# A change to a kernel

A Trainium2 kernel in raw Bass. Each change is traced through the code before it is run; then its result is given, and at the end why.

## The inputs

From the reference program:

~~~python
kernel_name = 'mk_conv_attn_hybrid_d4_conv_nhwc768_r4_2fae20'
~~~

The reference program's inputs, by name, type and shape:

~~~text
x: float32 [4, 16, 16, 192]
L0_conv_in_proj_w: float32 [192, 192]
L0_conv_conv_w: float32 [96, 1, 3, 3]
L0_conv_conv_b: float32 [96]
L0_conv_x_proj_w: float32 [4, 44, 96]
L0_conv_dt_projs_w: float32 [4, 96, 12]
L0_conv_dt_projs_b: float32 [4, 96]
L0_conv_A_logs: float32 [384, 16]
L0_conv_Ds: float32 [384]
L0_conv_out_norm_g: float32 [96]
L0_conv_out_norm_b: float32 [96]
L0_conv_out_proj_w: float32 [192, 96]
L1_conv_w_qkv: float32 [192, 576]
L1_conv_w_out: float32 [192, 192]
L2_attn_w_qkv: float32 [576, 192]
L2_attn_b_qkv: float32 [576]
L2_attn_w_proj: float32 [192, 192]
L2_attn_b_proj: float32 [192]
L2_attn_w_fc1: float32 [768, 192]
L2_attn_b_fc1: float32 [768]
L2_attn_w_fc2: float32 [192, 768]
L2_attn_b_fc2: float32 [192]
L2_attn_g1: float32 [192]
L2_attn_beta1: float32 [192]
L2_attn_g2: float32 [192]
L2_attn_beta2: float32 [192]
L2_attn_scales: float32 [13]
L2_ffn_gate_w: float32 [16, 192]
L2_ffn_w1: float32 [16, 512, 192]
L2_ffn_w2: float32 [16, 192, 512]
L2_ffn_w3: float32 [16, 512, 192]
L2_ffn_sw1: float32 [1024, 192]
L2_ffn_sw2: float32 [192, 1024]
L2_ffn_sw3: float32 [1024, 192]
L3_attn_w_qkv: float32 [192, 576]
L3_attn_b_qkv: float32 [576]
L3_attn_w_out: float32 [192, 192]
L3_attn_b_out: float32 [192]
L3_ffn_Wr: float32 [8, 192]
L3_ffn_Wi: float32 [8, 768, 192]
L3_ffn_bi: float32 [8, 768]
L3_ffn_Wo: float32 [8, 192, 768]
L3_ffn_bo: float32 [8, 192]
~~~

## The kernel

This version passes the check below. Parts that the changes do not touch are left out, as marked.

~~~python
import concourse.bass as bass
from concourse import mybir
from contextlib import ExitStack
import math
F32 = mybir.dt.float32
BF16 = mybir.dt.bfloat16
F16 = mybir.dt.float16
I16 = mybir.dt.int16
I32 = mybir.dt.int32
U32 = mybir.dt.uint32
ALU = mybir.AluOpType
ACT = mybir.ActivationFunctionType
# ... lines 13 to 21 left out
NT = T // P
# ... lines 23 to 175 left out
        S = lambda n: ctx.sem(f"l1_{n}")
# ... lines 177 to 211 left out
        before = inner.sb("before_f", [P, P])
# ... lines 213 to 271 left out
                v.tensor_copy(const["before"][:, :], before[:, :]).then_inc(constants, 1)
# ... lines 273 to 345 left out
        which = lambda n: ORDER[n // NG]
# ... lines 347 to 614 left out
def neighbour_layer(nc, K, X, D):
    with ExitStack() as stack:
# ... lines 617 to 642 left out
        S = lambda n: ctx.sem(f"l2_{n}")
        loaded, masked, x_turned, x_sb, cleared = S("loaded"), S("masked"), S("x_turned"), S("x_sb"), S("cleared")
        proj, high, split, v_proj, v_sb = S("proj"), S("high"), S("split"), S("v_proj"), S("v_sb")
        picked, picked_act, picked_vec = S("picked"), S("picked_act"), S("picked_vec")
# ... lines 647 to 660 left out
        with nc.Block() as block:
# ... lines 662 to 685 left out
            def _(v):
# ... lines 687 to 693 left out
                def take(u):
# ... lines 695 to 697 left out
                    v.wait_ge(picked, u + 1)
# ... lines 699 to 763 left out
            def _(act):
# ... lines 765 to 773 left out
                def take(u):
# ... lines 775 to 777 left out
                    act.wait_ge(picked, u + 1)
# ... lines 779 to 825 left out
            def _(pe):
# ... lines 827 to 844 left out
                def pick(u):
# ... lines 846 to 856 left out
                    pe.matmul(out, picks[:, col + 1, :], lo[:, src, span], start=False, stop=True).then_inc(picked, 1)
# ... lines 858 to 1018 left out
        S = lambda n: ctx.sem(f"l3_{n}")
# ... lines 1020 to 1474 left out
XW = 3 * P
# ... lines 1476 to 1481 left out
def expert_layer(nc, K, X, D, ln, pre, use, routed, tiles, gated, R, out=None):
# ... lines 1483 to 1493 left out
        sets = 1
    FIRST = len(plan)
    ROUTED = routed + OVER
    plan += [Block("routed", n, sets + n) for n in range(ROUTED)]
    sets += ROUTED
    if gated:
        plan += [Block("shared", q, sets) for q in range(4)]
        sets += 1
    STEPS = len(plan)
    def source(w):
        if gated and w in (0, sets - 1):
            return routed + (w > 0), None
        n = w - (1 if gated else 0)
        return (n, None) if n < routed else (None, n - routed)
    begins = [min(b for b in range(STEPS) if plan[b].wset == w) for w in range(sets)]
    ends = [max(b for b in range(STEPS) if plan[b].wset == w) for w in range(sets)]
    NST = 4
    DIRECT = 0 if gated else 3
    EARLY = (FIRST if gated else DIRECT) * PAIRS
    with ExitStack() as stack:
        ctx = Ctx(nc, stack)
        U = ctx.sb(f"{pre}_U", [P, NT, C])
        U16 = ctx.sb(f"{pre}_U16", [P, NT, XW], F16)
        xd = ctx.sb(f"{pre}_xd", [P, 4, PARTS_X, BS], F16)
        ga_f = ctx.sb(f"{pre}_ga_f", [CA, routed])
        gb_f = ctx.sb(f"{pre}_gb_f", [2 * CB, routed])
        ga = ctx.sb(f"{pre}_ga", [CA, 2, routed], F16)
        gb = ctx.sb(f"{pre}_gb", [2 * CB, 2, routed], F16)
        iota = ctx.sb(f"{pre}_iota", [P, routed])
        first = ctx.sb(f"{pre}_first", [P, routed])
        slots1 = None if gated else ctx.sb(f"{pre}_slots1", [P, BS], F16)
        seat = ctx.sb(f"{pre}_seat", [P, NT, routed])
        hot = None if gated else ctx.sb(f"{pre}_hot", [P, 2, NT, BS], F16)
        lg = ctx.sb(f"{pre}_lg", [P, NT, routed])
        mx = ctx.sb(f"{pre}_mx", [P, NT])
        best = ctx.sb(f"{pre}_best", [P, NT, 8])
        besti = ctx.sb(f"{pre}_besti", [P, NT, 8], U32)
        bestf = ctx.sb(f"{pre}_bestf", [P, NT, 8])
        wts = ctx.sb(f"{pre}_wts", [P, NT, 2])
        pick = ctx.sb(f"{pre}_pick", [P, 2, NT, routed])
        both = ctx.sb(f"{pre}_both", [P, NT, routed], BF16)
        comb = ctx.sb(f"{pre}_comb", [P, NT, routed])
        more = ctx.sb(f"{pre}_more", [P, routed])
        upto = ctx.sb(f"{pre}_upto", [P, routed])
        ones16 = ctx.sb(f"{pre}_ones", [P, routed])
        jump = ctx.sb(f"{pre}_jump", [P, routed])
        place = ctx.sb(f"{pre}_place", [P, NT, routed])
        tmp = ctx.sb(f"{pre}_tmp", [P, 2, NT, routed])
        slotf = ctx.sb(f"{pre}_slotf", [P, 2, NT])
        slot = ctx.sb(f"{pre}_slot", [P, 2 * NT], U32)
        past = ctx.sb(f"{pre}_past", [P, OVER, routed])
        whof = ctx.sb(f"{pre}_whof", [P, OVER])
        who = ctx.sb(f"{pre}_who", [P, OVER], I32)
        st_a = [ctx.sb(f"{pre}_sta{a}", [CA, NU]) for a in range(NST)]
        st_b = [ctx.sb(f"{pre}_stb{a}", [2 * CB, NU]) for a in range(NST)]
        st_d = [ctx.sb(f"{pre}_std{a}", [P, ND]) for a in range(NST)]
        wa_hi = [ctx.sb(f"{pre}_wa_hi{a}", [CA, NU], F16) for a in range(2)]
        wa_lo = [ctx.sb(f"{pre}_wa_lo{a}", [CA, NU], F16) for a in range(2)]
        wb_hi = [ctx.sb(f"{pre}_wb_hi{a}", [2 * CB, NU], F16) for a in range(2)]
        wb_lo = [ctx.sb(f"{pre}_wb_lo{a}", [2 * CB, NU], F16) for a in range(2)]
        wd_hi = [ctx.sb(f"{pre}_wd_hi{a}", [P, ND], F16) for a in range(2)]
        wd_lo = [ctx.sb(f"{pre}_wd_lo{a}", [P, ND], F16) for a in range(2)]
        bias = ctx.sb(f"{pre}_bias", [P, 4, tiles])
        xg = [ctx.sb(f"{pre}_xg{a}", [P, 2, XW], F16) for a in range(3)]
        xt = [ctx.sb(f"{pre}_xt{a}", [P, PARTS_X, BS], F16) for a in range(2)]
        act_out = ctx.sb(f"{pre}_act", [P, 3, BANK])
        h32 = ctx.sb(f"{pre}_h32", [P, 3, BANK])
        h_hi = ctx.sb(f"{pre}_h_hi", [P, 2, PAIRS, BANK], F16)
        h_lo = ctx.sb(f"{pre}_h_lo", [P, 2, PAIRS, BANK], F16)
        o_sb = ctx.sb(f"{pre}_o", [P, 2, 2, C])
        got = ctx.sb(f"{pre}_got", [P, NT, 2, C])
        bo = ctx.sb(f"{pre}_bo", [routed, C])
        combT = ctx.sb(f"{pre}_combT", [routed, T])
        ps = ctx.ps(f"ps_{pre}", [P, 8, BANK])
        half_bank = lambda n: ps[:, n, 0:PARTS_X * P].bitcast(F16)
        S = lambda n: ctx.sem(f"{pre}_{n}")
        loaded, gate_hi, gate_sb = S("loaded"), S("gate_hi"), S("gate_sb")
        w_in = [S(f"w_in{a}") for a in range(NST)]
        b_in = [S(f"b_in{a}") for a in range(4)]
        x_in = [S(f"x_in{a}") for a in range(3)]
        stored = [S(f"stored{a}") for a in range(2)]
        row_hi, row_lo, dense_turned, dense_sb = S("row_hi"), S("row_lo"), S("dense_turned"), S("dense_sb")
        logits, route, route_act, top = S("logits"), S("route"), S("route_act"), S("top")
        picked, ranked, placed, scattered = S("picked"), S("ranked"), S("placed"), S("scattered")
        comb_turned, comb_sb, bias_ps, bias_added = S("comb_turned"), S("comb_sb"), S("bias_ps"), S("bias_added")
        hi_ab, hi_d, lo_ab, lo_d = S("hi_ab"), S("hi_d"), S("lo_ab"), S("lo_d")
        early_high = S("early_high")
        turned, turned_sb, up, activated, h_full, h_high, h_done, down, taken, added = (
            S("turned"), S("turned_sb"), S("up"), S("activated"), S("h_full"), S("h_high"), S("h_done"), S("down"),
            S("taken"), S("added"))
        gathered = [S(f"gathered{t}") for t in range(NT)]
        combined, out_done = S("combined"), S("out_done")
        hot_ready = S("hot_ready")
        counts = ps[:, 5, 0:routed] if gated else ps[:, 6, NR:NR + routed]
        LOADS = 64 if gated else 96
        WD = 4
        shared_before = lambda b: sum(p.kind == "shared" for p in plan[:b])
        routed_before = lambda b: sum(p.kind == "routed" for p in plan[:b])
        with nc.Block() as block:
            @block.sync
            def _(sync):
                def load(w):
                    a = w % NST
                    if w >= NST:
                        sync.wait_ge(lo_ab, 2 * (w - NST + 1))
                        sync.wait_ge(lo_d, w - NST + 1)
                    expert, late = source(w)
                    if late is None:
                        rows = lambda n: slice(expert * n, (expert + 1) * n)
                    else:
                        if late == 0:
                            sync.wait_ge(placed, 2)
                        pick_up = sync.value_load(who[0:1, late:late + 1], min_val=0, max_val=routed - 1)
                        rows = lambda n: ds(pick_up * n, n)
                    sync.dma_start(st_a[a][:, :], D[f"{pre}_ua"][rows(CA), :]).then_inc(w_in[a], 16)
                    for half in range(2):
                        sync.dma_start(st_b[a][half * CB:(half + 1) * CB, :], D[f"{pre}_ub"][rows(CB), :]).then_inc(w_in[a], 16)
                    sync.dma_start(st_d[a][:, :], D[f"{pre}_dn"][rows(P), :]).then_inc(w_in[a], 16)
                    if not gated:
                        if w >= 4:
                            sync.wait_ge(activated, tiles * (w - 3))
                        sync.dma_start(bias[:, w % 4, :], D[f"{pre}_b"][rows(P), :]).then_inc(b_in[w % 4], 16)
                def load_rows(n):
                    if n == DIRECT:
                        sync.wait_ge(scattered, 16 * 2 * NT)
                    if n >= DIRECT + 3:
                        sync.wait_ge(turned, n - 2)
                    sync.dma_start(xg[n % 3][:, :, :], K["scratch_x"][n * BS:(n + 1) * BS, :].rearrange("(i p) c -> p i c", p=P)
                                   ).then_inc(x_in[n % 3], 16)
                def store(n):
                    sync.wait_ge(taken, n + 1)
                    sync.dma_start(K["scratch_y"][n * BS:(n + 1) * BS, :].rearrange("(i p) c -> p i c", p=P),
                                   o_sb[:, n % 2, :, :]).then_inc(stored[n % 2], 16)
                for dst, src in ((ga_f, f"{pre}_ga"), (gb_f, f"{pre}_gb"), (iota, "iota"), (first, "first")):
                    sync.dma_start(dst[:], D[src][:, 0:dst.shape[1]]).then_inc(loaded, 16)
                if not gated:
                    sync.dma_start(bo[:, :], D[f"{pre}_bo"]).then_inc(loaded, 16)
                    sync.dma_start(slots1[:, :], D["slots1"]).then_inc(loaded, 16)
                for w in range(NST):
                    load(w)
                clear_last(sync, K)
                ahead = NST
                for b in range(-2, STEPS + 2):
                    while ahead < sets and begins[ahead - NST] <= b - 1:
                        load(ahead)
                        ahead += 1
                    if 0 <= b + 2 < STEPS and plan[b + 2].kind == "routed" and plan[b + 2].arg >= DIRECT:
                        load_rows(plan[b + 2].arg)
                    if 0 <= b - 2 < STEPS and plan[b - 2].kind == "routed":
                        store(plan[b - 2].arg)
                        if plan[b - 2].arg == ROUTED - 1:
                            for n in range(2):
                                R.load(sync, D, n)
                if out is not None:
                    for t in range(NT):
                        sync.wait_ge(combined, min(2 * t + 3, 2 * NT))
                        sync.dma_start(out[t * P:(t + 1) * P, :], X[:, t, :]).then_inc(out_done, 16)
                    sync.wait_ge(out_done, 16 * NT)
            @block.gpsimd
            def _(pool):
                def high(k):
                    b, q = divmod(k, PAIRS)
                    if gated:
                        pool.wait_ge(h_full, k + 1)
                    else:
                        pool.wait_ge(activated, 2 * k + 2)
                    if b >= 2 and q == 0:
                        pool.wait_ge(down, b - 1)
                    src = h32[:, k % 3, :] if gated else act_out[:, k % 3, :]
                    pool.tensor_copy(h_hi[:, b % 2, q, :], src).then_inc(h_high, 1)
                def scatter(n):
                    j, t = divmod(n, NT)
                    if n == 0:
                        pool.wait_ge(K["scratch_clear"], 16)
# ... lines 1668 to 1673 stand in the diff
                def gather(t, j):
                    if t == 0 and j == 0:
                        for n in range(2):
                            pool.wait_ge(stored[n], 16 * ((ROUTED + 1 - n) // 2))
                    pool.indirect_dma_start(out=got[:, t, j, :], out_offset=None, in_=K["scratch_y"][:, :],
                                            in_offset=bass.IndirectOffsetOnAxis(ap=slot[:, j * NT + t:j * NT + t + 1], axis=0)
                                            ).then_inc(gathered[t], 16)
                moved = 0
                back = 0
                for k in range(EARLY, STEPS * PAIRS):
                    while moved < 2 * NT:
                        scatter(moved)
                        moved += 1
                    while gated and k >= (STEPS - 1) * PAIRS and back < 3 * (k + 1 - (STEPS - 1) * PAIRS):
                        gather(back // 2, back % 2)
                        back += 1
                    high(k)
                while back < 2 * NT:
                    gather(back // 2, back % 2)
                    back += 1
            @block.vector
            def _(v):
                step = Chain(v, route)
                ln.vector(v, use, X, U, 1e-5)
                for n in range(2):
                    at = slice(n * NT // 2, (n + 1) * NT // 2)
                    v.wait_ge(row_hi, 2 * n + 1)
                    v.scalar_tensor_tensor(U16[:, at, CA:2 * CA], U[:, at, 0:CA], XS, U16[:, at, 0:CA], ALU.mult, ALU.subtract).then_inc(row_lo, 1)
                    v.wait_ge(row_hi, 2 * n + 2)
                    v.scalar_tensor_tensor(U16[:, at, C + CA:2 * C], U[:, at, CA:C], XS, U16[:, at, 2 * CA:C + CA], ALU.mult, ALU.subtract).then_inc(row_lo, 1)
                v.wait_ge(gate_hi, 2)
                v.scalar_tensor_tensor(ga[:, 1, :], ga_f[:, :], WS, ga[:, 0, :], ALU.mult, ALU.subtract).then_inc(gate_sb, 1)
                v.scalar_tensor_tensor(gb[:, 1, :], gb_f[:, :], WS, gb[:, 0, :], ALU.mult, ALU.subtract).then_inc(gate_sb, 1)
                for q in (1, 3):
                    v.wait_ge(dense_turned, q + 1)
                    v.tensor_copy(xd[:, q, :, :].rearrange("p a t -> p (a t)"), half_bank(q)).then_inc(dense_sb, 1)
                def split_up(w):
                    a = w % 2
                    v.wait_ge(hi_ab, 2 * w + 1)
                    v.scalar_tensor_tensor(wa_lo[a][:, :], st_a[w % NST][:, :], WS, wa_hi[a][:, :], ALU.mult, ALU.subtract).then_inc(lo_ab, 1)
                    v.wait_ge(hi_ab, 2 * w + 2)
                    v.scalar_tensor_tensor(wb_lo[a][:, :], st_b[w % NST][:, :], WS, wb_hi[a][:, :], ALU.mult, ALU.subtract).then_inc(lo_ab, 1)
                def split_down(w):
                    a = w % 2
                    v.wait_ge(hi_d, w + 1)
                    v.scalar_tensor_tensor(wd_lo[a][:, :], st_d[w % NST][:, :], WS, wd_hi[a][:, :], ALU.mult, ALU.subtract).then_inc(lo_d, 1)
                def gate(k):
                    v.wait_ge(activated, k + 1)
                    if k >= 3:
                        v.wait_ge(h_done, k - 2)
                    v.scalar_tensor_tensor(h32[:, k % 3, :], ps[:, 2 * (k % 2) + 1, :], UNIT, act_out[:, k % 3, :],
                                           ALU.mult, ALU.mult).then_inc(h_full, 1)
                def low(k):
                    b, q = divmod(k, PAIRS)
                    if k < EARLY:
                        v.wait_ge(early_high, k + 1)
                    else:
                        v.wait_ge(h_high, k + 1 - EARLY)
                    src = h32[:, k % 3, :] if gated else act_out[:, k % 3, :]
                    v.tensor_tensor(h_lo[:, b % 2, q, :], src, h_hi[:, b % 2, q, :], ALU.subtract).then_inc(h_done, 1)
                def take_shared(b):
                    q = plan[b].arg
                    n = shared_before(b)
                    v.wait_ge(down, b + 1)
                    if n >= 4:
                        v.wait_ge(added, n - 3)
                    v.scalar_tensor_tensor(X[:, 2 * q:2 * q + 2, :], ps[:, 6 + b % 2, :].rearrange("p (i c) -> p i c", i=2)[:, :, 0:C],
                                           1 / WS, X[:, 2 * q:2 * q + 2, :], ALU.mult, ALU.add).then_inc(added, 1)
                split_up(0)
                v.wait_ge(logits, 1)
                lp = ps[:, 6, 0:NR].rearrange("p (t e) -> p t e", t=NT)
                spread = lambda a: a.unsqueeze(2).broadcast_to([P, NT, routed])
                if gated:
                    step(v.tensor_reduce(mx[:, :], lp, AX.X, ALU.max))
                    step(v.tensor_tensor(lg[:], lp, spread(mx[:, :]), ALU.subtract))
                    v.wait_ge(route_act, 1)
                    step(v.tensor_reduce(mx[:, :], lg[:], AX.X, ALU.add))
                    step(v.reciprocal(mx[:, :], mx[:, :]))
                    step(v.tensor_tensor(lg[:], lg[:], spread(mx[:, :]), ALU.mult))
                else:
                    step(v.tensor_scalar(lg[:], lp, UNIT, None, ALU.mult))
                for t in range(NT):
                    v.max(best[:, t, :], lg[:, t, :]).then_inc(top, 1)
# ... lines 1757 to 1765 left out
                v.tensor_tensor(both[:], pick[:, 0, :, :], pick[:, 1, :, :], ALU.add).then_inc(picked, 1)
# ... lines 1767 to 1779 left out
                v.wait_ge(ranked, 1)
# ... lines 1781 to 1801 left out
                v.tensor_copy(slot[:, :], slotf[:].rearrange("p j t -> p (j t)")).then_inc(placed, 1)
# ... lines 1803 to 1805 left out
                v.wait_ge(placed, 1)
                v.tensor_scalar(who[:, :], whof[:, :], float(routed - 1), None, ALU.min).then_inc(placed, 1)
# ... lines 1808 to 1832 left out
                if not gated:
                    step(v.tensor_tensor(comb[:], pick[:, 0, :, :], wts[:, :, 0:1].broadcast_to([P, NT, routed]), ALU.mult))
                    step(v.tensor_tensor(tmp[:, 0, :, :], pick[:, 1, :, :], wts[:, :, 1:2].broadcast_to([P, NT, routed]), ALU.mult))
                    v.tensor_tensor(comb[:], comb[:], tmp[:, 0, :, :], ALU.add).then_inc(picked, 1)
# ... lines 1837 to 1856 left out
            def _(act):
# ... lines 1858 to 1874 left out
                for n in range(2):
                    at = slice(n * NT // 2, (n + 1) * NT // 2)
                    ln.done(act, use, (n + 1) * NT // 2 - 1)
                    act.activation(U16[:, at, 0:CA], U[:, at, 0:CA], ACT.Copy, scale=XS).then_inc(row_hi, 1)
                    act.activation(U16[:, at, 2 * CA:C + CA], U[:, at, CA:C], ACT.Copy, scale=XS).then_inc(row_hi, 1)
# ... lines 1880 to 1942 left out
            def _(pe):
                for q in range(4):
                    pe.wait_ge(row_lo, 2 * (q // 2 + 1))
                    pe.wait_ge(row_hi, 2 * (q // 2 + 1))
                    for part in range(PARTS_X):
                        for i in range(2):
                            mm = pe.transpose(half_bank(q)[:, part * BS + i * P:part * BS + (i + 1) * P],
                                              U16[:, 2 * q + i, part * P:(part + 1) * P], K["identh"][:, :])
# ... lines 1951 to 1963 left out
                def turn(b):
                    n = plan[b].arg
                    if n < DIRECT:
                        pe.wait_ge(hot_ready, NT * (n + 1))
                        pe.wait_ge(turned_sb, n)
                        for part in range(PARTS_X):
                            out = ps[:, 4 + part // 2, (part % 2) * BS:(part % 2 + 1) * BS]
                            for t in range(NT):
                                mm = pe.matmul(out, U16[:, t, part * P:(part + 1) * P], hot[:, n % 2, t, :], start=(t == 0), stop=(t == NT - 1))
# ... lines 1973 to 2028 left out
                def rank():
                    pe.wait_ge(picked, 1)
# ... lines 2031 to 2038 left out
                    mm.then_inc(ranked, 1)
# ... lines 2040 to 2044 left out
                for b in range(STEPS):
                    if b or not gated:
                        up_block(b)
                    if b == 2 and gated:
                        pe.wait_ge(placed, 2)
# ... lines 2050 to 2054 left out
                if not gated:
                    pe.wait_ge(picked, 2)
# ... lines 2057 to 2096 left out
    def load(self, sync, D, w):
        if w >= 5:
            sync.wait_ge(self.lo_done, {5: 3, 6: 6, 7: 18}[w])
        a, b, d = self.raw(w)
        sync.dma_start(a, D["g_ua"][w * CA:(w + 1) * CA, :]).then_inc(self.w_in[w], 16)
        for half in range(2):
            sync.dma_start(b[half * CB:(half + 1) * CB, :], D["g_ub"][w * CB:(w + 1) * CB, :]).then_inc(self.w_in[w], 16)
        sync.dma_start(d, D["g_dn"][w * P:(w + 1) * P, :]).then_inc(self.w_in[w], 16)
    def parts(self, n):
        w, i = divmod(n, 3)
        hi, lo = (self.dn[:, w, k, :] if i == 2 else self.up[:, w, 2 * i + k, :] for k in range(2))
        return self.raw(w)[i], hi, lo
    def high(self, act, n):
        w, i = divmod(n, 3)
        src, hi, lo = self.parts(n)
        act.wait_ge(self.w_in[w], 64)
        if w >= 5:
            act.wait_ge(self.lo_done, 3 * (9 - w) + 3)
        act.activation(hi, src, ACT.Copy, scale=WS).then_inc(self.hi_done, 1)
    def low(self, v, n):
        src, hi, lo = self.parts(n)
        v.wait_ge(self.hi_done, n + 1)
        v.scalar_tensor_tensor(lo, src, WS, hi, ALU.mult, ALU.subtract).then_inc(self.lo_done, 1)
def last_layer(nc, K, X, D, ln, use, R, out):
    NR = NT * GE
    UNIT = 1 / (XS * WS)
    EARLY = 2 * G_DIRECT
    with ExitStack() as stack:
        ctx = Ctx(nc, stack)
        front = ctx.sb("g_front", [P, 2 * NT * C])
        U = front[:, 0:NT * C].rearrange("p (t c) -> p t c", c=C)
        xd = front[:, NT * C:2 * NT * C].bitcast(F16).rearrange("p (q a t) -> p q a t", q=4, a=PARTS_X)
        got = front[:, :].rearrange("p (t j c) -> p t j c", t=NT, j=2)
        U16 = ctx.sb("g_U16", [P, NT, XW], F16)
        ga_f = ctx.sb("g_ga_f", [CA, GE])
        gb_f = ctx.sb("g_gb_f", [2 * CB, GE])
        ga = ctx.sb("g_ga", [CA, 2, GE], F16)
        gb = ctx.sb("g_gb", [2 * CB, 2, GE], F16)
        iota = ctx.sb("g_iota", [P, 16])
        first = ctx.sb("g_first", [P, GE])
        slots1 = ctx.sb("g_slots1", [P, P], F16)
        seat = ctx.sb("g_seat", [P, NT, GE])
        hot = ctx.sb("g_hot", [P, G_DIRECT, NT, P], F16)
        lg = ctx.sb("g_lg", [P, NT, GE])
        best = ctx.sb("g_best", [P, NT, 8])
        besti = ctx.sb("g_besti", [P, NT, 8], U32)
        bestf = ctx.sb("g_bestf", [P, NT, 8])
        wts = ctx.sb("g_wts", [P, NT, 2])
        pick = ctx.sb("g_pick", [P, 2, NT, GE])
        both = ctx.sb("g_both", [P, NT, GE], BF16)
        comb = ctx.sb("g_comb", [P, NT, GE])
        more = ctx.sb("g_more", [P, GE])
        upto = ctx.sb("g_upto", [P, GE])
        ones = ctx.sb("g_ones", [P, GE])
        jump = ctx.sb("g_jump", [P, GE])
        place = ctx.sb("g_place", [P, NT, GE])
        tmp = ctx.sb("g_tmp", [P, 2, NT, GE])
        slotf = ctx.sb("g_slotf", [P, 2, NT])
        slot = ctx.sb("g_slot", [P, 2 * NT], U32)
        past = ctx.sb("g_past", [P, G_OVER, GE])
        whof = ctx.sb("g_whof", [P, G_OVER])
        who = ctx.sb("g_who", [P, G_OVER], I32)
        late_dn = [R.dn_in[0][:, :].bitcast(F16), R.dn_in[1][:, :].bitcast(F16), ctx.sb("g_late_dn", [P, 2 * GD], F16)[:, :]]
        late_up = [R.up_in[a][:, :, :].rearrange("p a c -> p (a c)").bitcast(F16) for a in range(2)]
        late_bias = ctx.sb("g_late_bias", [P, 2, GT])
        xg = [ctx.sb(f"g_xg{a}", [P, XW], F16) for a in range(3)]
        xt = [ctx.sb(f"g_xt{a}", [P, PARTS_X, P], F16) for a in range(2)]
        act_out = ctx.sb("g_act", [P, 3, G_TRIO])
        h_hi = ctx.sb("g_h_hi", [P, 2, 2, G_TRIO], F16)
        h_lo = ctx.sb("g_h_lo", [P, 2, 2, G_TRIO], F16)
        o_sb = ctx.sb("g_o", [P, 2, C])
        warm = ctx.sb("g_warm", [P, 1])
        bo = ctx.sb("g_bo", [GE, C])
        combT = ctx.sb("g_combT", [GE, T])
        ps = ctx.ps("ps_g", [P, 8, BANK])
        half_bank = lambda n: ps[:, n, 0:PARTS_X * P].bitcast(F16)
        S = lambda n: ctx.sem(f"g_{n}")
        loaded, gate_hi, gate_sb = S("loaded"), S("gate_hi"), S("gate_sb")
        x_in = [S(f"x_in{a}") for a in range(3)]
        d_in = [S(f"d_in{a}") for a in range(3)]
        stored = [S(f"stored{a}") for a in range(2)]
        row_hi, row_lo, dense_turned, dense_sb = S("row_hi"), S("row_lo"), S("dense_turned"), S("dense_sb")
        logits, route, route_act, top = S("logits"), S("route"), S("route_act"), S("top")
        picked, ranked, placed, scattered = S("picked"), S("ranked"), S("placed"), S("scattered")
        comb_turned, comb_sb, bias_ps, bias_added = S("comb_turned"), S("comb_sb"), S("bias_ps"), S("bias_added")
        hot_ready, up_copied, early_high = S("hot_ready"), S("up_copied"), S("early_high")
        turned, turned_sb, up, activated, h_high, h_done, down, taken = (
            S("turned"), S("turned_sb"), S("up"), S("activated"), S("h_high"), S("h_done"), S("down"), S("taken"))
        gathered = [S(f"gathered{t}") for t in range(NT)]
        combined, out_done = S("combined"), S("out_done")
        counts = ps[:, 6, NR:NR + GE]
        with nc.Block() as block:
            @block.sync
            def _(sync):
                def load_rows(b):
                    if b == G_DIRECT:
                        sync.wait_ge(scattered, 16 * 2 * NT)
                    if b >= G_DIRECT + 3:
                        sync.wait_ge(turned, b - 2)
                    sync.dma_start(xg[b % 3][:, :], K["scratch_x"][b * P:(b + 1) * P, :]).then_inc(x_in[b % 3], 16)
                def load_down(d):
                    if d == 0:
                        sync.wait_ge(placed, 2)
                        sync.wait_ge(R.lo_done, 3 * GE)
                    if d >= 3:
                        sync.wait_ge(down, GE + d - 2)
                    expert = sync.value_load(who[0:1, d:d + 1], min_val=0, max_val=GE - 1)
                    sync.dma_start(late_dn[d % 3], R.dn[:, :, :, :].rearrange("p e a c -> p (e a c)")[:, ds(expert * (2 * GD), 2 * GD)]
                                   ).then_inc(d_in[d % 3], 16)
                def store(b):
                    sync.wait_ge(taken, b + 1)
                    sync.dma_start(K["scratch_y"][b * P:(b + 1) * P, :], o_sb[:, b % 2, :]).then_inc(stored[b % 2], 16)
                for dst, src in ((ga_f, "g_ga"), (gb_f, "g_gb"), (iota, "iota"), (first, "g_first"), (bo, "g_bo"), (slots1, "slots1")):
                    sync.dma_start(dst[:, :], D[src][:, 0:dst.shape[1]]).then_inc(loaded, 16)
                clear_last(sync, K)
                for b in range(-2, G_BLOCKS + 2):
                    if G_DIRECT <= b + 2 < G_BLOCKS:
                        load_rows(b + 2)
                    if 0 <= b - 2:
                        store(b - 2)
                    if 0 <= b + 2 - GE < G_OVER:
                        load_down(b + 2 - GE)
                for t in range(NT):
                    sync.wait_ge(combined, min(2 * t + 3, 2 * NT))
                    sync.dma_start(out[t * P:(t + 1) * P, :], X[:, t, :]).then_inc(out_done, 16)
                sync.wait_ge(out_done, 16 * NT)
            @block.gpsimd
# ... lines 2224 to 2229 stand in the diff
                def gather(t, j):
                    pool.indirect_dma_start(out=got[:, t, j, :], out_offset=None, in_=K["scratch_y"][:, :],
                                            in_offset=bass.IndirectOffsetOnAxis(ap=slot[:, j * NT + t:j * NT + t + 1], axis=0)
                                            ).then_inc(gathered[t], 16)
                pool.wait_ge(K["scratch_clear"], 16)
                pool.wait_ge(row_lo, 4)
                pool.wait_ge(row_hi, 4)
                pool.wait_ge(placed, 1)
                for n in range(2 * NT):
                    scatter(n)
                for k in range(EARLY, 2 * G_BLOCKS):
                    b, g = divmod(k, 2)
                    pool.wait_ge(activated, 3 * k + 3)
                    if g == 0:
                        pool.wait_ge(down, b - 1)
                    pool.tensor_copy(h_hi[:, b % 2, g, :], act_out[:, k % 3, :]).then_inc(h_high, 1)
                for n in range(2):
                    pool.wait_ge(stored[n], 16 * ((G_BLOCKS + 1 - n) // 2))
                for t in range(NT):
                    for j in range(2):
                        gather(t, j)
            @block.vector
            def _(v):
                step = Chain(v, route)
                ln.vector(v, use, X, U, 1e-5)
                for n in range(2):
                    at = slice(n * NT // 2, (n + 1) * NT // 2)
                    v.wait_ge(row_hi, 2 * n + 1)
                    v.scalar_tensor_tensor(U16[:, at, CA:2 * CA], U[:, at, 0:CA], XS, U16[:, at, 0:CA], ALU.mult, ALU.subtract).then_inc(row_lo, 1)
                    v.wait_ge(row_hi, 2 * n + 2)
                    v.scalar_tensor_tensor(U16[:, at, C + CA:2 * C], U[:, at, CA:C], XS, U16[:, at, 2 * CA:C + CA], ALU.mult, ALU.subtract).then_inc(row_lo, 1)
                v.wait_ge(gate_hi, 2)
                v.scalar_tensor_tensor(ga[:, 1, :], ga_f[:, :], WS, ga[:, 0, :], ALU.mult, ALU.subtract).then_inc(gate_sb, 1)
                v.scalar_tensor_tensor(gb[:, 1, :], gb_f[:, :], WS, gb[:, 0, :], ALU.mult, ALU.subtract).then_inc(gate_sb, 1)
                for q in (1, 3):
                    v.wait_ge(dense_turned, q + 1)
                    v.tensor_copy(xd[:, q, :, :].rearrange("p a t -> p (a t)"), half_bank(q)).then_inc(dense_sb, 1)
                def low(k):
                    b, g = divmod(k, 2)
                    if k < EARLY:
                        v.wait_ge(early_high, k + 1)
                    else:
                        v.wait_ge(h_high, k + 1 - EARLY)
                    v.tensor_tensor(h_lo[:, b % 2, g, :], act_out[:, k % 3, :], h_hi[:, b % 2, g, :], ALU.subtract).then_inc(h_done, 1)
                def one_hot(b):
                    for t in range(NT):
                        v.tensor_scalar(hot[:, b, t, :], slots1[:, :], seat[:, t, b:b + 1], None, ALU.is_equal).then_inc(hot_ready, 1)
                def copy_up(d):
                    if d == 0:
                        v.wait_ge(R.lo_done, 3 * GE)
                        v.wait_ge(R.bias_in, 16)
                    if d >= 2:
                        v.wait_ge(up, 2 * (GE + d - 1))
                        v.wait_ge(activated, 6 * (GE + d - 1))
                    expert = v.value_load(who[0:1, d:d + 1], min_val=0, max_val=GE - 1)
                    v.tensor_copy(late_up[d % 2], R.up[:, :, :, :].rearrange("p e a c -> p (e a c)")[:, ds(expert * (4 * GU), 4 * GU)]
                                  ).then_inc(up_copied, 1)
                    v.tensor_copy(late_bias[:, d % 2, :], R.bias[:, :, :].rearrange("p e f -> p (e f)")[:, ds(expert * GT, GT)]
                                  ).then_inc(up_copied, 1)
                v.wait_ge(logits, 1)
                lp = ps[:, 6, 0:NR].rearrange("p (t e) -> p t e", t=NT)
                step(v.tensor_scalar(lg[:], lp, UNIT, None, ALU.mult))
                for t in range(NT):
                    v.max(best[:, t, :], lg[:, t, :]).then_inc(top, 1)
                for t in range(NT):
                    v.wait_ge(top, t + 1)
                    v.max_index(besti[:, t, :], best[:, t, :], lg[:, t, :]).then_inc(top, 1)
                v.wait_ge(top, 2 * NT)
                step(v.tensor_copy(bestf[:], besti[:]))
                v.wait_ge(loaded, 96)
                grid = iota[:, 0:GE].unsqueeze(1).broadcast_to([P, NT, GE])
                for j in range(2):
                    step(v.tensor_tensor(pick[:, j, :, :], grid, bestf[:, :, j:j + 1].broadcast_to([P, NT, GE]), ALU.is_equal))
                v.tensor_tensor(both[:], pick[:, 0, :, :], pick[:, 1, :, :], ALU.add).then_inc(picked, 1)
                step(v.memset(ones[:, :], 1.0))
                step(v.tensor_tensor(wts[:, :, 1], best[:, :, 1], best[:, :, 0], ALU.subtract))
                v.wait_ge(route_act, 1)
                step(v.tensor_scalar(wts[:, :, 0], wts[:, :, 1], 1.0, None, ALU.add))
                step(v.reciprocal(wts[:, :, 0], wts[:, :, 0]))
                step(v.tensor_tensor(wts[:, :, 1], wts[:, :, 1], wts[:, :, 0], ALU.mult))
                rank = ps[:, 7, 0:NR].rearrange("p (t e) -> p t e", t=NT)
                v.wait_ge(ranked, 1)
                v.wait_ge(picked, 1)
# ... lines 2313 to 2327 left out
                v.tensor_copy(slot[:, :], slotf[:].rearrange("p j t -> p (j t)")).then_inc(placed, 1)
# ... lines 2329 to 2331 left out
                v.wait_ge(placed, 1)
                v.tensor_scalar(who[:, :], whof[:, :], float(GE - 1), None, ALU.min).then_inc(placed, 1)
                one_hot(1)
                one_hot(2)
                v.wait_ge(placed, 2)
# ... lines 2337 to 2349 left out
                v.tensor_tensor(comb[:], comb[:], tmp[:, 0, :, :], ALU.add).then_inc(picked, 1)
# ... lines 2351 to 2370 left out
            def _(act):
# ... lines 2372 to 2375 left out
                for n in range(2):
                    at = slice(n * NT // 2, (n + 1) * NT // 2)
                    ln.done(act, use, (n + 1) * NT // 2 - 1)
                    act.activation(U16[:, at, 0:CA], U[:, at, 0:CA], ACT.Copy, scale=XS).then_inc(row_hi, 1)
                    act.activation(U16[:, at, 2 * CA:C + CA], U[:, at, CA:C], ACT.Copy, scale=XS).then_inc(row_hi, 1)
# ... lines 2381 to 2425 left out
            def _(pe):
                for q in range(4):
                    pe.wait_ge(row_lo, 2 * (q // 2 + 1))
                    pe.wait_ge(row_hi, 2 * (q // 2 + 1))
                    for part in range(PARTS_X):
                        for i in range(2):
                            mm = pe.transpose(half_bank(q)[:, part * BS + i * P:part * BS + (i + 1) * P],
                                              U16[:, 2 * q + i, part * P:(part + 1) * P], K["identh"][:, :])
# ... lines 2434 to 2446 left out
                def turn(b):
                    if b >= 2:
                        pe.wait_ge(turned_sb, b - 1)
                    if b < G_DIRECT:
                        pe.wait_ge(hot_ready, NT * (b + 1))
                        for part in range(PARTS_X):
                            for t in range(NT):
                                mm = pe.matmul(ps[:, 4 + b % 2, part * P:(part + 1) * P], U16[:, t, part * P:(part + 1) * P],
# ... lines 2455 to 2502 left out
                pe.wait_ge(picked, 1)
# ... lines 2504 to 2510 left out
                mm.then_inc(ranked, 1)
# ... lines 2512 to 2519 left out
                pe.wait_ge(picked, 2)
# ... lines 2521 to 2553 left out
        S = lambda n: ctx.sem(f"l5_{n}")
# ... lines 2555 to 2718 left out
             "before": ctx.sb("before", [P, P], BF16), "all": ctx.sb("all", [P, P], BF16),
# ... lines 2720 to 2863 left out
~~~

## The check

Each version is built for the chip and then run in the instruction-level simulator with its race detector on. The run must end, and the outputs must be finite and agree with the reference within bounds. A version can fail by a data race, a semaphore race, a deadlock, NaN or inf, wrong values, a read of memory that it has not written, or a refusal by the build. The simulator fills memory that was never written with NaN and refuses most reads of bytes that still belong to an earlier tile. The race detector takes semaphore waits and drains, with what follows from them, as order. Queue order serves between TensorE's matmuls and transposes, except in the row-tile case below; on another engine it does not order a compute instruction's write after an earlier compute instruction's read, whatever the distance. It also counts as data races, when nothing orders them, two engines on one PSUM bank and 32-partition quadrant, reads included; two matmuls from different row tiles of one tiling mode into one bank and quadrant; and two Pool instructions in which different Q7 cores both read or both write the same 16 partitions, the cores being counted from each operand's start partition. A wait on an engine's compute instruction covers its earlier compute instructions. Most reads of SBUF or PSUM bytes last written under another tensor's name are refused, padding included.

## Change 1, to the kernel above

~~~diff
--- before.py
+++ after.py
@@ -1668,6 +1668,8 @@
                         pool.wait_ge(row_lo, 4)
                         pool.wait_ge(row_hi, 4)
                         pool.wait_ge(placed, 1)
+                    if n >= 2:
+                        pool.wait_ge(scattered, 16 * (n - 1))
                     pool.indirect_dma_start(out=K["scratch_x"][:, :],
                                             out_offset=bass.IndirectOffsetOnAxis(ap=slot[:, n:n + 1], axis=0),
                                             in_=U16[:, t, :], in_offset=None).then_inc(scattered, 16)
@@ -2224,6 +2226,8 @@
             def _(pool):
                 def scatter(n):
                     j, t = divmod(n, NT)
+                    if n >= 2:
+                        pool.wait_ge(scattered, 16 * (n - 1))
                     pool.indirect_dma_start(out=K["scratch_x"][:, :],
                                             out_offset=bass.IndirectOffsetOnAxis(ap=slot[:, n:n + 1], axis=0),
                                             in_=U16[:, t, :], in_offset=None).then_inc(scattered, 16)
~~~

### Trace

1. Hunk one, `expert_layer`, Pool queue: `scatter(n)` gains, for `n >= 2`, `pool.wait_ge(scattered, 16 * (n - 1))` before its indirect DMA. Hunk two, `last_layer`, Pool queue: the same line in its `scatter(n)`. Touched: semaphore `scattered` of each layer, and the timing of DMAs from `U16[:, t, :]` to `K["scratch_x"]` with offsets `slot[:, n:n + 1]`. No buffer, bank, shape or index changes.

2. Trip count. Tile indices `2 * q + i` with q up to 3 and i up to 1 reach 7, and `range(4)` covers the rows in pairs, so NT = 8. The loops `while moved < 2 * NT` and `for n in range(2 * NT)` issue n = 0..15. Each DMA carries `.then_inc(scattered, 16)`, total 256, which equals the other consumer's `sync.wait_ge(scattered, 16 * 2 * NT)`.

3. Can the new wait block for ever? At n = 2 it needs 16, and DMAs 0 and 1 supply 32. At n = 8 it needs 112 against 128 supplied. At n = 15 it needs 224 against 240 supplied. The supply is always one DMA larger than the demand, and those DMAs were issued earlier on the same queue. They depend on `row_lo`, `row_hi`, `placed` and `scratch_clear`, whose waits stand before scatter 0 and are unchanged. Nothing that Pool does later is needed by a scatter. The threshold is reachable; deadlock is closed.

4. Does delaying Pool block `high(k)`? In `expert_layer` the scatters all run before the first `high` in both versions, so Pool's order of issue is the same. `load_rows` at `DIRECT` still waits for 256. The cost is time only.

5. Who may meet the new wait? At n = 2 Pool has issued DMA 0 and DMA 1 with no wait between them, since the guard starts at `n >= 2`. Both raise the same `scattered`. The wait for 16 is intended to mean that DMA 0 is finished. The Trainium skill's page "DMA: Bandwidth & Descriptors" says that DMAs, even through the same engine and queue, are not ordered in completion, and that when two in flight share one semaphore a wait can be filled by the later one's engine completions. So 16 can come from DMA 1 alone, or from 8 increments of each.

6. Does a later trip repair it? At n = 3 the wait is 32, with DMAs 0, 1 and 2 issued. If the wait of step 5 passed through DMA 1, DMA 0 may still be open while DMA 2 starts; 32 can be DMAs 1 and 2, or 0 and 1. At n = 8 the wait is 112 with eight DMAs issued for 128: any seven of those not yet fixed will do. At n = 15, 224 of 240 leaves 16 unidentified increments open. No trip waits for 16 * n, the only value that would name all issued DMAs. The ambiguity is present from n = 2 through n = 15, in both layers.

7. Is it harmless for data? Nothing in the scatter reuses a buffer under this wait: `U16` and `slot` are read only, and the destination rows are consumed after 256. Even if any seven DMAs satisfy the wait, no bytes become wrong. But the check counts a wait that different increments can meet as a fault by itself, whatever the data.

8. Do the surrounding printed DMA waits have this form? `scattered` is otherwise waited on only at its total of 256. `x_in[n % 3]`, `stored[n % 2]`, `w_in[a]` and `gathered[t]` are split by slot or tile; `stored` is waited on by Pool at its full total, and `out_done` at 16 * NT. `loaded` at 96 in `last_layer` is the total of its six loads. The new line is therefore the only printed wait at a partial sum of concurrent DMA completions on one semaphore.

9. Could another order between DMA 0 and DMA 1 save it? Between them Pool executes `scatter(1)`, which has no wait: `n == 0` guards the first block and `n >= 2` the new one. Issue order is all that relates them, and it gives no completion order.

10. Weighing. Deadlock, values and data hazards are closed. The partial-count wait is open on every schedule, first in `expert_layer` at n = 2 where DMAs 0 and 1 both feed `scattered`. The forecast is a semaphore race, with some chance that the detector treats one queue's increments as ordered.

Verdict before the run: it fails with a semaphore race (chance of passing: 10 in 100).

### Result

The version failed with a semaphore race.

~~~text
SemaphoreRace: Pool (I-7607) waits for semaphore $122 m_scattered >= 16, which can be met by Pool (I-7601) (incremented it to 16) and also by Pool (I-7604) (incremented it to 32): on hardware the wait may pass after either.
~~~

## Trying a fix

Step 5 found it: the wait is `scattered` >= 16 at n = 2, semaphore $122 `m_scattered`; I-7601 (to 16) and I-7604 (to 32) are scatters 0 and 1. A repair must count every scatter issued; pair waits keep two open. Step 6 covers both layers.

~~~diff
--- before.py
+++ after.py
@@ -1669,6 +1669,6 @@
                         pool.wait_ge(row_hi, 4)
                         pool.wait_ge(placed, 1)
-                    if n >= 2:
-                        pool.wait_ge(scattered, 16 * (n - 1))
+                    if n >= 2 and n % 2 == 0:
+                        pool.wait_ge(scattered, 16 * n)
                     pool.indirect_dma_start(out=K["scratch_x"][:, :],
                                             out_offset=bass.IndirectOffsetOnAxis(ap=slot[:, n:n + 1], axis=0),
@@ -2227,6 +2227,6 @@
                 def scatter(n):
                     j, t = divmod(n, NT)
-                    if n >= 2:
-                        pool.wait_ge(scattered, 16 * (n - 1))
+                    if n >= 2 and n % 2 == 0:
+                        pool.wait_ge(scattered, 16 * n)
                     pool.indirect_dma_start(out=K["scratch_x"][:, :],
                                             out_offset=bass.IndirectOffsetOnAxis(ap=slot[:, n:n + 1], axis=0),
~~~

At even n exactly n scatters have been issued, so 16 * n needs every increment, and later ones are ordered after the wait. At odd n, scatter n - 2 was finished by the preceding even wait. At most two stay open. The largest threshold is 224, already supplied by scatters 0 to 13; the total remains 256. No semaphore or buffer is added. The remaining risk is another fault that the first report hid. Chance of passing: 95 in 100.

The patched version passed the check.

The run confirms that the even-n wait for `16 * n` passes the check; the patched version was not run on a chip. It cures the ambiguous wait and keeps at most two scatters open, but orders more than needed: an even scatter n also waits for scatter n - 1, so that overlap is given up. "A repair must count every scatter issued" is too strong: semaphores split by parity could each count their own. No run tested the `last_layer` hunk alone.

## Why change 1 failed

The rule, for DMAs that share one semaphore, is that an increment which a wait does not count must be ordered after the wait or after the increments that the wait counted. The message says that on hardware the wait may pass after either of two scatters, and the Trainium skill's page "DMA: Bandwidth & Descriptors" supports it: two DMAs in flight on one semaphore can fill each other's count. Before the change the one printed wait on `scattered` in each layer was for the whole 256, which leaves no increment uncounted.

A chip would likely come to no harm (not run): the wait protects no bytes, since the scatters only read `U16` and `slot`, and `load_rows` still waited for the full 256. The kernel without these waits passed the check.

The trace in hindsight. Steps 5, 6 and 9 decided it and hold: DMA 0 and DMA 1 are both issued before the first new wait, and nothing but issue order relates them. Step 2 infers NT = 8 from loop bounds, since `NT = T // P` is printed without T; the failure at n = 2 does not depend on it. The result settles the doubt in step 10 about whether the detector orders one queue's increments: it does not order these DMA completions. The pattern that step 6 finds in `last_layer` is not named by the message, and the patched version changes it in the same way, to the value 16 * n that step 6 names.

To carry over. When a change adds a throttle on DMAs that share one semaphore, check that each increment a wait does not count is ordered after the wait or after the increments that it counts. A wait for the full sum of the increments issued so far, with the later ones issued after it, meets this. A smaller threshold is safe if the uncounted increments are ordered after the counted ones; issue order between two DMAs in flight does not give that, even if no data depends on the wait.
